# Gated block in raw Bass: head-cumulative attention, top-1 expert routing through DRAM slots, and a pipelined per-block expert MLP

A Trainium2 kernel in raw Bass, reviewed for correctness before it was run.

## The reference

~~~python
import numpy as np
import jax
import jax.numpy as jnp
def _softmax(x, axis=-1):
    return jax.nn.softmax(x, axis=axis)
def _gelu(x):
    return jax.nn.gelu(x, approximate=True)
def _silu(x):
    return jax.nn.silu(x)
def _sigmoid(x):
    return jax.nn.sigmoid(x)
def _layernorm(x, axis=-1, eps=1e-05):
    m = jnp.mean(x, axis=axis, keepdims=True)
    v = jnp.var(x, axis=axis, keepdims=True)
    return (x - m) / jnp.sqrt(v + eps)
def _scatter_add(tgt, idx, src, axis=0):
    return tgt.at[idx].add(src)
def _segment_sum(src, seg, n):
    return jax.ops.segment_sum(src, seg, n)
kernel_name = 'mk_flamingo_gated_d1_seqx_r8_bcef39'
def setup_inputs(seed: int=0):
    np.random.seed(seed)
    _w = jnp.asarray
    def _rec_inputs():
        import jax
        import jax.numpy as jnp
        _rk = jax.random.key(seed)
        x = 0.0001212 + 1 * jax.random.normal(jax.random.fold_in(_rk, 1), (8, 128, 128), jnp.float32)
        _lenS = 128 - jax.random.randint(jax.random.fold_in(_rk, 7), (8,), 0, max(1, 128 // 4) + 1, jnp.int32)
        _lenS2 = 128 - jax.random.randint(jax.random.fold_in(_rk, 8), (8,), 0, max(1, 128 // 4) + 1, jnp.int32)
        _ctx_1024P = jax.random.normal(jax.random.fold_in(_rk, 11), (8, 16, 128), jnp.float32)
        _ctx_1024c = jax.random.dirichlet(jax.random.fold_in(_rk, 511), 0.3 * jnp.ones((16,), jnp.float32), (8, 128))
        _ctx_1024t = jnp.einsum('bsk,bkd->bsd', _ctx_1024c, _ctx_1024P)
        _ctx_1024t = _ctx_1024t * jax.lax.rsqrt(jnp.mean(jnp.square(_ctx_1024t)) + 1e-12) * 0.953939
        ctx_1024 = -0.000125008 + 0.999885 * (_ctx_1024t + 0.3 * jax.random.normal(jax.random.fold_in(_rk, 611), (8, 128, 128), jnp.float32))
        _g = jax.random.normal(jax.random.fold_in(_rk, 9001), (2, 1), jnp.float32)
        _g = jnp.sign(_g) * jnp.maximum(jnp.abs(_g), 1.0) + (_g == 0) * 1.0
        g_xattn = _g[0]
        g_ffn = _g[1]
        return (x, ctx_1024, g_xattn, g_ffn)
    x, ctx_1024, g_xattn, g_ffn = _rec_inputs()
    def _L0_xattn_setup():
        import jax, jax.numpy as jnp
        import numpy as np
        B, L, D_MODEL, N_HEADS = (4, 1024, 128, 16)
        D_DEPTH = D_MODEL // N_HEADS
        def _split_heads(x):
            b, l, _ = x.shape
            return x.reshape(b, l, N_HEADS, D_DEPTH).transpose(0, 2, 1, 3)
        def _combine_heads(x):
            b, _, l, _ = x.shape
            return x.transpose(0, 2, 1, 3).reshape(b, l, D_MODEL)
        key = jax.random.key(seed)
        ks = jax.random.split(key, 8)
        s = 1.0 / np.sqrt(D_MODEL)
        return {'v': jax.random.normal(ks[0], (B, L, D_MODEL), dtype=jnp.float32), 'k': jax.random.normal(ks[1], (B, L, D_MODEL), dtype=jnp.float32), 'q': jax.random.normal(ks[2], (B, L, D_MODEL), dtype=jnp.float32), 'wq_w': jax.random.normal(ks[3], (D_MODEL, D_MODEL), dtype=jnp.float32) * s, 'wq_b': jnp.zeros((D_MODEL,), jnp.float32), 'wk_w': jax.random.normal(ks[4], (D_MODEL, D_MODEL), dtype=jnp.float32) * s, 'wk_b': jnp.zeros((D_MODEL,), jnp.float32), 'wv_w': jax.random.normal(ks[5], (D_MODEL, D_MODEL), dtype=jnp.float32) * s, 'wv_b': jnp.zeros((D_MODEL,), jnp.float32), 'wc_w': jax.random.normal(ks[6], (D_MODEL, D_MODEL), dtype=jnp.float32) * s, 'wc_b': jnp.zeros((D_MODEL,), jnp.float32)}
    _L0_xattn_all = _L0_xattn_setup()
    _L0_xattn_in = {k: v for k, v in _L0_xattn_all.items() if k in ('wq_w', 'wq_b', 'wk_w', 'wk_b', 'wv_w', 'wv_b', 'wc_w', 'wc_b')}
    del _L0_xattn_all
    def _L0_ffn_setup():
        import jax, jax.numpy as jnp
        import numpy as np
        B, S, D, E, F = (2, 256, 128, 8, 512)
        key = jax.random.key(seed)
        ks = jax.random.split(key, 4)
        return {'hidden_states': jax.random.normal(ks[0], (B, S, D), dtype=jnp.float32), 'Wr': jax.random.normal(ks[1], (D, E), dtype=jnp.float32) * (1.0 / np.sqrt(D)), 'W1': jax.random.normal(ks[2], (E, D, F), dtype=jnp.float32) * (1.0 / np.sqrt(D)), 'b1': jnp.zeros((E, F), dtype=jnp.float32), 'W2': jax.random.normal(ks[3], (E, F, D), dtype=jnp.float32) * (1.0 / np.sqrt(F)), 'b2': jnp.zeros((E, D), dtype=jnp.float32)}
    _L0_ffn_all = _L0_ffn_setup()
    _L0_ffn_in = {k: v for k, v in _L0_ffn_all.items() if k in ('Wr', 'W1', 'b1', 'W2', 'b2')}
    del _L0_ffn_all
    return {'x': x, 'ctx_1024': ctx_1024, 'g_xattn': g_xattn, 'g_ffn': g_ffn, 'L0_xattn_wq_w': _L0_xattn_in['wq_w'], 'L0_xattn_wq_b': _L0_xattn_in['wq_b'], 'L0_xattn_wk_w': _L0_xattn_in['wk_w'], 'L0_xattn_wk_b': _L0_xattn_in['wk_b'], 'L0_xattn_wv_w': _L0_xattn_in['wv_w'], 'L0_xattn_wv_b': _L0_xattn_in['wv_b'], 'L0_xattn_wc_w': _L0_xattn_in['wc_w'], 'L0_xattn_wc_b': _L0_xattn_in['wc_b'], 'L0_ffn_Wr': _L0_ffn_in['Wr'], 'L0_ffn_W1': _L0_ffn_in['W1'], 'L0_ffn_b1': _L0_ffn_in['b1'], 'L0_ffn_W2': _L0_ffn_in['W2'], 'L0_ffn_b2': _L0_ffn_in['b2']}
def reference(x, ctx_1024, g_xattn, g_ffn, L0_xattn_wq_w, L0_xattn_wq_b, L0_xattn_wk_w, L0_xattn_wk_b, L0_xattn_wv_w, L0_xattn_wv_b, L0_xattn_wc_w, L0_xattn_wc_b, L0_ffn_Wr, L0_ffn_W1, L0_ffn_b1, L0_ffn_W2, L0_ffn_b2):
    import jax
    import jax.numpy as jnp
    def _L0_xattn_ref(v, k, q, wq_w, wq_b, wk_w, wk_b, wv_w, wv_b, wc_w, wc_b):
        import jax, jax.numpy as jnp
        import numpy as np
        B, L, D_MODEL, N_HEADS = (4, 1024, 128, 16)
        D_DEPTH = D_MODEL // N_HEADS
        def _split_heads(x):
            b, l, _ = x.shape
            return x.reshape(b, l, N_HEADS, D_DEPTH).transpose(0, 2, 1, 3)
        def _combine_heads(x):
            b, _, l, _ = x.shape
            return x.transpose(0, 2, 1, 3).reshape(b, l, D_MODEL)
        q_heads = jax.nn.elu(_split_heads(q @ wq_w + wq_b)) + 1.0
        k_heads = jax.nn.elu(_split_heads(k @ wk_w + wk_b)) + 1.0
        v_heads = _split_heads(v @ wv_w + wv_b)
        k_cumsum = jnp.cumsum(k_heads, axis=1)
        attn_free = q_heads * (k_heads / k_cumsum) * v_heads
        return _combine_heads(attn_free) @ wc_w + wc_b
    def _L0_ffn_ref(hidden_states, Wr, W1, b1, W2, b2):
        import jax, jax.numpy as jnp
        import numpy as np
        B, S, D, E, F = (2, 256, 128, 8, 512)
        b, s, d = hidden_states.shape
        e = Wr.shape[1]
        x = hidden_states.reshape(b * s, d)
        router_logits = x @ Wr
        router_probs = jax.nn.softmax(router_logits, axis=-1)
        expert_idx = jnp.argmax(router_probs, axis=-1)
        p_max = jnp.max(router_probs, axis=-1, keepdims=True)
        def expert_mlp(w1, bb1, w2, bb2):
            h = jax.nn.gelu(x @ w1 + bb1, approximate=False)
            return h @ w2 + bb2
        outs = jax.vmap(expert_mlp)(W1, b1, W2, b2)
        onehot = jax.nn.one_hot(expert_idx, e, dtype=x.dtype)
        next_states = jnp.einsum('te,etd->td', onehot, outs)
        out = p_max * next_states
        return out.reshape(b, s, d)
    x = x + jnp.tanh(g_xattn[0]) * _L0_xattn_ref(ctx_1024, ctx_1024, _layernorm(x, axis=-1), L0_xattn_wq_w, L0_xattn_wq_b, L0_xattn_wk_w, L0_xattn_wk_b, L0_xattn_wv_w, L0_xattn_wv_b, L0_xattn_wc_w, L0_xattn_wc_b)
    x = x + jnp.tanh(g_ffn[0]) * _L0_ffn_ref(_layernorm(x, axis=-1), L0_ffn_Wr, L0_ffn_W1, L0_ffn_b1, L0_ffn_W2, L0_ffn_b2)
    return x
_drawn_inputs = setup_inputs
def setup_inputs(seed=0):
    import zlib
    import numpy as np
    out = dict(_drawn_inputs(seed))
    spreads = {'L0_xattn_wq_b': (0.0, 0.27),
     'L0_xattn_wk_b': (0.0, 0.34),
     'L0_xattn_wv_b': (0.0, 0.1),
     'L0_xattn_wc_b': (0.0, 0.1),
     'L0_ffn_b1': (0.0, 0.345),
     'L0_ffn_b2': (0.0, 0.1)}
    factors = {}
    for name, (base, spread) in spreads.items():
        noise = np.random.default_rng([zlib.crc32(name.encode()), seed]).standard_normal(out[name].shape)
        drawn = base * np.exp(spread * noise) if base else spread * noise
        out[name] = jnp.asarray(drawn.astype(out[name].dtype))
    for name, factor in factors.items():
        out[name] = (out[name] * factor).astype(out[name].dtype)
    return out
~~~

## The kernel

A first version; none has passed the check yet.

The kernel computes both gated residual steps on five hand-synchronised engines. Attention runs feature-major, so the cumulative sum over heads becomes one matmul with a mask. Tokens are then ranked by expert with counting matmuls, scattered as rows (data, mean, rstd, gate, token id) into 128-row expert blocks in DRAM, and read back. Fifteen blocks go through a two-deep pipeline of weight load, hidden matmul, Gelu, output matmul and residual, and each result is scattered to its token rows, with padding rows dropped by the bounds check.

~~~python
from contextlib import ExitStack
import concourse.bass as bass
from concourse import mybir
ALU = mybir.AluOpType
ACT = mybir.ActivationFunctionType
F32 = mybir.dt.float32
BF16 = mybir.dt.bfloat16
I32 = mybir.dt.int32
U32 = mybir.dt.uint32
AX_X = mybir.AxisListType.X
P = 128
HEADS = 16
EPS = 1e-5
NO_TOKEN = 65535
def gated_block_kernel(nc, x, ctx, g_xattn, g_ffn, wq, bq, wk, bk, wv, bv, wc, bc, wr, w1, b1, w2, b2, out):
    B, S, D = x.shape
    E, _, F = w1.shape
    T = B * S
    NT = T // P
    NH = 2
    TH = NT // NH
    W = TH * P
    FC = F // P
    BLOCKS = (T + E * (P - 1)) // P
    GROUPS = [(0, 4), (4, 8), (8, 12), (12, BLOCKS)]
    MU, RS, GATE, ID, ROW = D, D + 1, D + 2, D + 3, D + 4
    NB = F + D
    assert S == P and D == P and W == 512 and F == 512 and BLOCKS == 15 and E == 8
    x_rows = x.rearrange("b p d -> p b d")
    ctx_rows = ctx.rearrange("b p d -> p b d")
    out_rows = out.rearrange("b p d -> (b p) d")
    slots = nc.dram_tensor("slots", (BLOCKS * P, ROW), F32).ap()
    with ExitStack() as stack:
        def sb(name, shape, dt=F32):
            return stack.enter_context(nc.sbuf_tensor(name, shape, dt))
        def sem(name):
            return stack.enter_context(nc.semaphore(name))
        x_sb = sb("x_sb", [P, NT, D])
        c_sb = sb("c_sb", [P, NT, D])
        wq_sb, wk_sb, wv_sb, wc_sb = (sb(n, [P, D]) for n in ("wq_sb", "wk_sb", "wv_sb", "wc_sb"))
        wr_sb = sb("wr_sb", [P, E])
        bq_sb, bk_sb, bv_sb = (sb(n, [P, 1]) for n in ("bq_sb", "bk_sb", "bv_sb"))
        bc_sb = sb("bc_sb", [P, D])
        g_sb = sb("g_sb", [P, 2])
        be_sb = sb("be_sb", [E, NB])
        w2_sb = sb("w2_sb", [P, E, FC, D])
        diff = sb("diff", [P, P])
        ident = sb("ident", [P, P])
        diff_i = sb("diff_i", [P, P], I32)
        depth_diff = sb("depth_diff", [P, P], I32)
        same_depth = sb("same_depth", [P, P])
        minus_half = sb("minus_half", [P, TH])
        head_sum = sb("head_sum", [P, P])
        before = sb("before", [P, P], BF16)
        ones = sb("ones", [P, P], BF16)
        rev = sb("rev", [P, E])
        ediff = sb("ediff", [P, E, E])
        earlier = sb("earlier", [P, E, E])
        first_slot = sb("first_slot", [1, BLOCKS])
        no_rows = sb("no_rows", [P, BLOCKS * ROW], U32)
        stats = sb("stats", [P, NT, 6])
        mv = sb("mv", [P, NT, 2])
        xn = sb("xn", [P, NT, D])
        tg = sb("tg", [P, 2])
        xb = sb("xb", [P, NT, D])
        cT, xnT, kexp, krelu, qexp, qrelu, kf, qf, inv, share, qk, attn = (
            sb(n, [P, T]) for n in ("cT", "xnT", "kexp", "krelu", "qexp", "qrelu", "kf", "qf", "inv", "share", "qk", "attn"))
        rows = sb("rows", [P, NT, ROW])
        stats2 = sb("stats2", [P, NT, 6])
        xn2 = sb("xn2", [P, NT, D])
        xn2T = sb("xn2T", [P, T])
        logit = sb("logit", [P, NT, E])
        top = sb("top", [P, NT])
        below = sb("below", [P, NT, E])
        expo = sb("expo", [P, NT, E])
        total = sb("total", [P, NT])
        pmax = sb("pmax", [P, NT])
        hit = sb("hit", [P, NT, E])
        score = sb("score", [P, NT, E])
        best = sb("best", [P, NT])
        onehot = sb("onehot", [P, NT, E], BF16)
        padded = sb("padded", [P, E], I32)
        room = sb("room", [P, E], I32)
        eprod = sb("eprod", [P, E, E])
        base = sb("base", [P, E])
        stop_of = sb("stop_of", [1, E])
        passed = sb("passed", [1, BLOCKS, E])
        eb_f = sb("eb_f", [1, BLOCKS])
        eb = sb("eb", [1, BLOCKS], I32)
        place = sb("place", [P, NT, E])
        placed = sb("placed", [P, NT, E])
        pos_f = sb("pos_f", [P, NT])
        pos = sb("pos", [P, NT], I32)
        b_hi, b_mid, b_lo = (sb(n, [E, NB], BF16) for n in ("b_hi", "b_mid", "b_lo"))
        b_r1 = sb("b_r1", [E, NB])
        b_r2 = sb("b_r2", [E, NB])
        b_parts = sb("b_parts", [3, E, NB], BF16)
        slot_rows = sb("slot_rows", [P, BLOCKS, ROW])
        sx = sb("sx", [P, BLOCKS, D])
        sxT = sb("sxT", [P, BLOCKS, P])
        w1_sb = sb("w1_sb", [P, 2, F])
        hid = sb("hid", [P, 2, FC, P])
        res = sb("res", [P, BLOCKS, D])
        ps = [stack.enter_context(nc.psum_tensor(f"ps{i}", [P, 512], F32)) for i in range(8)]
        x_in = [sem(f"x_in{h}") for h in range(NH)]
        c_in = [sem(f"c_in{h}") for h in range(NH)]
        wk_in, wq_in, wv_in, g_in, bc_in, wc_in, wr_in, be_in, bparts_in, w2_in = (
            sem(n) for n in ("wk_in", "wq_in", "wv_in", "g_in", "bc_in", "wc_in", "wr_in", "be_in", "bparts_in", "w2_in"))
        slots_cleared, slots_written = sem("slots_cleared"), sem("slots_written")
        rows_in = [sem(f"rows_in{g}") for g in range(len(GROUPS))]
        w1_in = [sem("w1_in0"), sem("w1_in1")]
        stored = sem("stored")
        diff_made, ident_made, masks_made, ones_made, norow_made, ids_made, iotas_made = (
            sem(n) for n in ("diff_made", "ident_made", "masks_made", "ones_made", "norow_made", "ids_made", "iotas_made"))
        half_made, eps_done, eps2_done = sem("half_made"), sem("eps_done"), sem("eps2_done")
        inv_done = sem("inv_done")
        depth_made, earlier_made = sem("depth_made"), sem("earlier_made")
        (st_done, mv_done, rstd_done, xn_done, cT_ps, cT_done, xnT_ps, xnT_done, k_ps, q_ps, v_ps, sum_ps,
         k_act, q_act, kf_done, qf_done, share_done, qk_done, attn_done, tg_done, xb_done, y_ps, x1_done) = (
            sem(n) for n in ("st_done", "mv_done", "rstd_done", "xn_done", "cT_ps", "cT_done", "xnT_ps", "xnT_done",
                             "k_ps", "q_ps", "v_ps", "sum_ps", "k_act", "q_act", "kf_done", "qf_done",
                             "share_done", "qk_done", "attn_done", "tg_done", "xb_done", "y_ps", "x1_done"))
        (st2_done, mv2_done, rstd2_done, xn2_done, xn2T_ps, xn2T_done, logit_ps, logit_done, top_done, below_done,
         expo_done, total_done, pmax_done, gate_done, hit_done, score_done, best_done, onehot_done, count_ps,
         route_step, eb_done, place_done, pos_done) = (
            sem(n) for n in ("st2_done", "mv2_done", "rstd2_done", "xn2_done", "xn2T_ps", "xn2T_done", "logit_ps",
                             "logit_done", "top_done", "below_done", "expo_done", "total_done", "pmax_done",
                             "gate_done", "hit_done", "score_done", "best_done", "onehot_done", "count_ps",
                             "route_step", "eb_done", "place_done", "pos_done"))
        bsplit, sx_done, sxT_ps, sxT_done, h_ps, hid_done, e_ps, res_done = (
            sem(n) for n in ("bsplit", "sx_done", "sxT_ps", "sxT_done", "h_ps", "hid_done", "e_ps", "res_done"))
        block = stack.enter_context(nc.Block())
        @block.sync
        def _(sp):
            for h in range(NH):
                t = slice(h * TH, (h + 1) * TH)
                sp.dma_start(x_sb[:, t, :], x_rows[:, t, :]).then_inc(x_in[h], 16)
                sp.dma_start(c_sb[:, t, :], ctx_rows[:, t, :]).then_inc(c_in[h], 16)
            sp.dma_start(wc_sb[:], wc).then_inc(wc_in, 16)
            sp.dma_start(wr_sb[:], wr).then_inc(wr_in, 16)
            sp.wait_ge(norow_made, 1)
            sp.dma_start(slots.rearrange("(p b) r -> p (b r)", p=P),
                         no_rows[:].bitcast(F32)).then_inc(slots_cleared, 16)
            sp.wait_ge(bsplit, 5)
            for j, part in enumerate((b_hi, b_mid, b_lo)):
                sp.dma_start(b_parts[j:j + 1, :, :], part[:]).then_inc(bparts_in, 16)
            sp.dma_start(w2_sb[:], w2.rearrange("e (c p) d -> p e c d", p=P)).then_inc(w2_in, 16)
            sp.wait_ge(slots_written, 16 * NT)
            for g, (a, z) in enumerate(GROUPS):
                sp.dma_start(slot_rows[:, a:z, :],
                             slots[a * P:z * P, :].rearrange("(b p) r -> p b r", p=P)).then_inc(rows_in[g], 16)
            def load_w1(b, u, used):
                e = sp.value_load(eb[0:1, bass.ds(b, 1)], min_val=0, max_val=E - 1)
                if used is not None:
                    sp.wait_ge(h_ps, used)
                sp.dma_start(w1_sb[:, u, :], w1[bass.ds(e, 1), :, :].rearrange("o d f -> d (o f)")).then_inc(w1_in[u], 16)
            sp.wait_ge(eb_done, 1)
            load_w1(0, 0, None)
            load_w1(1, 1, None)
            with sp.Fori(1, BLOCKS // 2) as i:
                for u in range(2):
                    load_w1(2 * i + u, u, 2 * i + u - 1)
            load_w1(BLOCKS - 1, 0, BLOCKS - 2)
        @block.gpsimd
        def _(pool):
            pool.iota(diff[:], [[1, P]], base=P, channel_multiplier=-1,
                      allow_small_or_imprecise_dtypes=True).then_inc(diff_made, 1)
            pool.memset(minus_half[:], -0.5).then_inc(half_made, 1)
            pool.memset(no_rows[:], NO_TOKEN).then_inc(norow_made, 1)
            pool.memset(ones[:], 1.0).then_inc(ones_made, 1)
            pool.iota(rows[:, :, ID].bitcast(I32), [[P, NT]], base=0, channel_multiplier=1).then_inc(ids_made, 1)
            pool.iota(rev[:], [[-1, E]], base=E, channel_multiplier=0,
                      allow_small_or_imprecise_dtypes=True).then_inc(iotas_made, 1)
            pool.iota(ediff[:], [[1, E], [-1, E]], base=0, channel_multiplier=0,
                      allow_small_or_imprecise_dtypes=True).then_inc(iotas_made, 1)
            pool.iota(first_slot[:], [[P, BLOCKS]], base=0, channel_multiplier=0,
                      allow_small_or_imprecise_dtypes=True).then_inc(iotas_made, 1)
            def rstd(h, var, var_done, eps_done, done):
                pool.wait_ge(var_done, (h + 1) * TH)
                pool.tensor_scalar(var, var, EPS, None, ALU.add).then_inc(eps_done, 1)
                pool.wait_ge(eps_done, h + 1)
                pool.tensor_tensor(var, var, minus_half[:], ALU.pow).then_inc(done, 1)
            pool.wait_ge(half_made, 1)
            for h in range(NH):
                rstd(h, mv[:, h * TH:(h + 1) * TH, 1], mv_done, eps_done, rstd_done)
            for h in range(NH):
                s = slice(h * W, (h + 1) * W)
                pool.wait_ge(inv_done, h + 1)
                pool.wait_ge(kf_done, h + 1)
                pool.tensor_tensor(share[:, s], kf[:, s], inv[:, s], ALU.mult).then_inc(share_done, 1)
                pool.wait_ge(qf_done, h + 1)
                pool.wait_ge(share_done, h + 1)
                pool.tensor_tensor(qk[:, s], qf[:, s], share[:, s], ALU.mult).then_inc(qk_done, 1)
            for h in range(NH):
                rstd(h, rows[:, h * TH:(h + 1) * TH, RS], mv2_done, eps2_done, rstd2_done)
            pool.wait_ge(slots_cleared, 16)
            pool.wait_ge(ids_made, 1)
            pool.wait_ge(gate_done, 1)
            pool.wait_ge(pos_done, 1)
            for t in range(NT):
                pool.indirect_dma_start(
                    out=slots, out_offset=bass.IndirectOffsetOnAxis(ap=pos[:, t:t + 1].bitcast(U32), axis=0),
                    in_=rows[:, t, :], in_offset=None).then_inc(slots_written, 16)
            for b in range(BLOCKS):
                pool.wait_ge(res_done, b + 1)
                pool.indirect_dma_start(
                    out=out_rows,
                    out_offset=bass.IndirectOffsetOnAxis(ap=slot_rows[:, b, ID:ID + 1].bitcast(U32), axis=0),
                    in_=res[:, b, :], in_offset=None, bounds_check=T - 1, oob_is_err=False).then_inc(stored, 16)
            pool.wait_ge(stored, 16 * BLOCKS)
        @block.scalar
        def _(act):
            act.dma_start(wk_sb[:], wk).then_inc(wk_in, 16)
            act.dma_start(bk_sb[:], bk.rearrange("(d o) -> d o", o=1)).then_inc(wk_in, 16)
            act.dma_start(wq_sb[:], wq).then_inc(wq_in, 16)
            act.dma_start(bq_sb[:], bq.rearrange("(d o) -> d o", o=1)).then_inc(wq_in, 16)
            act.dma_start(wv_sb[:], wv).then_inc(wv_in, 16)
            act.dma_start(bv_sb[:], bv.rearrange("(d o) -> d o", o=1)).then_inc(wv_in, 16)
            act.dma_start(g_sb[:, 0:1], g_xattn.partition_broadcast(P)).then_inc(g_in, 16)
            act.dma_start(g_sb[:, 1:2], g_ffn.partition_broadcast(P)).then_inc(g_in, 16)
            act.dma_start(bc_sb[:], bc.partition_broadcast(P)).then_inc(bc_in, 16)
            act.dma_start(be_sb[:, 0:F], b1).then_inc(be_in, 16)
            act.dma_start(be_sb[:, F:NB], b2).then_inc(be_in, 16)
            act.wait_ge(g_in, 32)
            act.activation(tg[:], g_sb[:], ACT.Tanh).then_inc(tg_done, 1)
            for h in range(NH):
                s = slice(h * W, (h + 1) * W)
                act.wait_ge(cT_ps, h + 1)
                act.activation(cT[:, s], ps[4 * h][:], ACT.Copy).then_inc(cT_done, 1)
                act.wait_ge(k_ps, h + 1)
                act.wait_ge(wk_in, 32)
                act.activation(kexp[:, s], ps[4 * h + 2][:], ACT.Exp, bias=bk_sb[:]).then_inc(k_act, 1)
                act.activation(krelu[:, s], ps[4 * h + 2][:], ACT.Relu, bias=bk_sb[:]).then_inc(k_act, 1)
                act.wait_ge(q_ps, h + 1)
                act.wait_ge(wq_in, 32)
                act.activation(qexp[:, s], ps[4 * h + 3][:], ACT.Exp, bias=bq_sb[:]).then_inc(q_act, 1)
                act.activation(qrelu[:, s], ps[4 * h + 3][:], ACT.Relu, bias=bq_sb[:]).then_inc(q_act, 1)
            for h in range(NH):
                s = slice(h * W, (h + 1) * W)
                act.wait_ge(xn2T_ps, h + 1)
                act.activation(xn2T[:, s], ps[4 * h + 3][:], ACT.Copy).then_inc(xn2T_done, 1)
            act.wait_ge(below_done, 1)
            act.activation(expo[:], below[:], ACT.Exp).then_inc(expo_done, 1)
            for g, (a, z) in enumerate(GROUPS):
                act.wait_ge(sxT_ps, g + 1)
                act.activation(sxT[:, a:z, :], ps[4 + g][:, 0:(z - a) * P].rearrange("p (b s) -> p b s", s=P),
                               ACT.Copy).then_inc(sxT_done, 1)
            def gelu(b, u):
                act.wait_ge(h_ps, b + 1)
                act.activation(hid[:, u, :, :], ps[u][:].rearrange("p (c s) -> p c s", c=FC),
                               ACT.Gelu).then_inc(hid_done, 1)
            gelu(0, 0)
            gelu(1, 1)
            with act.Fori(1, BLOCKS // 2) as i:
                for u in range(2):
                    act.wait_ge(e_ps, 2 * i + u - 1)
                    gelu(2 * i + u, u)
            act.wait_ge(e_ps, BLOCKS - 2)
            gelu(BLOCKS - 1, 0)
        @block.vector
        def _(dve):
            dve.wait_ge(diff_made, 1)
            dve.tensor_scalar(ident[:], diff[:], float(P), None, ALU.is_equal).then_inc(ident_made, 1)
            dve.tensor_copy(diff_i[:], diff[:]).then_inc(depth_made, 1)
            dve.wait_ge(depth_made, 1)
            dve.tensor_scalar(depth_diff[:], diff_i[:], D // HEADS - 1, None, ALU.bitwise_and).then_inc(depth_made, 1)
            dve.wait_ge(depth_made, 2)
            dve.tensor_scalar(same_depth[:], depth_diff[:], 0.0, None, ALU.is_equal).then_inc(depth_made, 1)
            dve.tensor_scalar(before[:], diff[:], float(P), None, ALU.is_gt).then_inc(masks_made, 1)
            for h in range(NH):
                dve.wait_ge(x_in[h], 16)
                for t in range(h * TH, (h + 1) * TH):
                    dve.bn_stats(stats[:, t, :], x_sb[:, t, :]).then_inc(st_done, 1)
                for t in range(h * TH, (h + 1) * TH):
                    dve.wait_ge(st_done, t + 1)
                    dve.bn_aggr(mv[:, t, :], stats[:, t, :]).then_inc(mv_done, 1)
                ts = slice(h * TH, (h + 1) * TH)
                dve.wait_ge(rstd_done, h + 1)
                for t in range(h * TH, (h + 1) * TH):
                    last = dve.tensor_scalar(xn[:, t, :], x_sb[:, t, :], mv[:, t, 0:1], mv[:, t, 1:2],
                                             ALU.subtract, ALU.mult)
                last.then_inc(xn_done, 1)
            dve.wait_ge(depth_made, 3)
            dve.scalar_tensor_tensor(head_sum[:], diff[:], float(P), same_depth[:], ALU.is_ge, ALU.mult).then_inc(masks_made, 1)
            dve.wait_ge(tg_done, 1)
            dve.wait_ge(bc_in, 16)
            for h in range(NH):
                ts = slice(h * TH, (h + 1) * TH)
                s = slice(h * W, (h + 1) * W)
                A, Bk, C = ps[4 * h], ps[4 * h + 1], ps[4 * h + 2]
                dve.wait_ge(xnT_ps, h + 1)
                dve.tensor_copy(xnT[:, s], Bk[:]).then_inc(xnT_done, 1)
                dve.scalar_tensor_tensor(xb[:, ts, :], bc_sb[:].unsqueeze(1).broadcast_to([P, TH, D]), tg[:, 0:1],
                                         x_sb[:, ts, :], ALU.mult, ALU.add).then_inc(xb_done, 1)
                dve.wait_ge(k_act, 2 * h + 2)
                dve.scalar_tensor_tensor(kf[:, s], kexp[:, s], 1.0, krelu[:, s], ALU.min, ALU.add).then_inc(kf_done, 1)
                dve.wait_ge(q_act, 2 * h + 2)
                dve.scalar_tensor_tensor(qf[:, s], qexp[:, s], 1.0, qrelu[:, s], ALU.min, ALU.add).then_inc(qf_done, 1)
            for h in range(NH):
                dve.wait_ge(sum_ps, h + 1)
                dve.reciprocal(inv[:, h * W:(h + 1) * W], ps[4 * h + 1][:]).then_inc(inv_done, 1)
            dve.wait_ge(wv_in, 32)
            for h in range(NH):
                ts = slice(h * TH, (h + 1) * TH)
                s = slice(h * W, (h + 1) * W)
                A, Bk, C = ps[4 * h], ps[4 * h + 1], ps[4 * h + 2]
                dve.wait_ge(v_ps, h + 1)
                dve.wait_ge(qk_done, h + 1)
                dve.scalar_tensor_tensor(attn[:, s], A[:], bv_sb[:], qk[:, s], ALU.add, ALU.mult).then_inc(attn_done, 1)
            for h in range(NH):
                ts = slice(h * TH, (h + 1) * TH)
                C = ps[4 * h + 2]
                dve.wait_ge(y_ps, h + 1)
                dve.wait_ge(xb_done, h + 1)
                dve.scalar_tensor_tensor(rows[:, ts, 0:D], C[:].rearrange("p (t d) -> p t d", d=D), tg[:, 0:1],
                                         xb[:, ts, :], ALU.mult, ALU.add).then_inc(x1_done, 1)
                dve.wait_ge(x1_done, h + 1)
                for t in range(h * TH, (h + 1) * TH):
                    dve.bn_stats(stats2[:, t, :], rows[:, t, 0:D]).then_inc(st2_done, 1)
                for t in range(h * TH, (h + 1) * TH):
                    dve.wait_ge(st2_done, t + 1)
                    dve.bn_aggr(rows[:, t, MU:MU + 2], stats2[:, t, :]).then_inc(mv2_done, 1)
                dve.wait_ge(rstd2_done, h + 1)
                for t in range(h * TH, (h + 1) * TH):
                    last = dve.tensor_scalar(xn2[:, t, :], rows[:, t, 0:D], rows[:, t, MU:MU + 1], rows[:, t, RS:RS + 1],
                                             ALU.subtract, ALU.mult)
                last.then_inc(xn2_done, 1)
            dve.wait_ge(be_in, 32)
            dve.tensor_copy(b_hi[:], be_sb[:]).then_inc(bsplit, 1)
            dve.wait_ge(bsplit, 1)
            dve.tensor_tensor(b_r1[:], be_sb[:], b_hi[:], ALU.subtract).then_inc(bsplit, 1)
            dve.wait_ge(bsplit, 2)
            dve.tensor_copy(b_mid[:], b_r1[:]).then_inc(bsplit, 1)
            dve.wait_ge(bsplit, 3)
            dve.tensor_tensor(b_r2[:], b_r1[:], b_mid[:], ALU.subtract).then_inc(bsplit, 1)
            dve.wait_ge(bsplit, 4)
            dve.tensor_copy(b_lo[:], b_r2[:]).then_inc(bsplit, 1)
            dve.wait_ge(iotas_made, 3)
            dve.tensor_scalar(earlier[:], ediff[:], 0.0, None, ALU.is_gt).then_inc(earlier_made, 1)
            te = [P, NT, E]
            for h in range(NH):
                dve.wait_ge(logit_ps, h + 1)
                dve.tensor_copy(logit[:, h * TH:(h + 1) * TH, :],
                                ps[4 * h][:, 0:TH * E].rearrange("p (t e) -> p t e", e=E)).then_inc(logit_done, 1)
            dve.wait_ge(logit_done, NH)
            dve.reduce_max(top[:], logit[:], AX_X).then_inc(top_done, 1)
            dve.wait_ge(top_done, 1)
            dve.tensor_tensor(hit[:], logit[:], top[:].unsqueeze(2).broadcast_to(te), ALU.is_equal).then_inc(hit_done, 1)
            dve.tensor_tensor(below[:], logit[:], top[:].unsqueeze(2).broadcast_to(te), ALU.subtract).then_inc(below_done, 1)
            dve.wait_ge(hit_done, 1)
            dve.tensor_tensor(score[:], hit[:], rev[:].unsqueeze(1).broadcast_to(te), ALU.mult).then_inc(score_done, 1)
            dve.wait_ge(score_done, 1)
            dve.reduce_max(best[:], score[:], AX_X).then_inc(best_done, 1)
            dve.wait_ge(best_done, 1)
            dve.tensor_tensor(onehot[:], score[:], best[:].unsqueeze(2).broadcast_to(te), ALU.is_equal).then_inc(onehot_done, 1)
            dve.wait_ge(expo_done, 1)
            dve.reduce_sum(total[:], expo[:], AX_X).then_inc(total_done, 1)
            dve.wait_ge(total_done, 1)
            dve.reciprocal(pmax[:], total[:]).then_inc(pmax_done, 1)
            dve.wait_ge(pmax_done, 1)
            dve.tensor_scalar(rows[:, :, GATE], pmax[:], tg[:, 1:2], None, ALU.mult).then_inc(gate_done, 1)
            rank, many = ps[1][:, 0:NT * E], ps[1][:, NT * E:NT * E + E]
            dve.wait_ge(count_ps, 1)
            dve.tensor_scalar(padded[:], many, float(P - 1), None, ALU.add).then_inc(route_step, 1)
            dve.wait_ge(route_step, 1)
            dve.tensor_scalar(room[:], padded[:], 7, 7, ALU.logical_shift_right, ALU.logical_shift_left).then_inc(route_step, 1)
            dve.wait_ge(route_step, 2)
            dve.wait_ge(earlier_made, 1)
            dve.tensor_tensor(eprod[:], earlier[:], room[:].unsqueeze(1).broadcast_to([P, E, E]), ALU.mult).then_inc(route_step, 1)
            dve.wait_ge(route_step, 3)
            dve.reduce_sum(base[:], eprod[:], AX_X).then_inc(route_step, 1)
            dve.wait_ge(route_step, 4)
            dve.tensor_tensor(place[:], rank.rearrange("p (t e) -> p t e", e=E),
                              base[:].unsqueeze(1).broadcast_to(te), ALU.add).then_inc(route_step, 1)
            dve.wait_ge(route_step, 5)
            dve.tensor_tensor(placed[:], place[:], onehot[:], ALU.mult).then_inc(route_step, 1)
            dve.wait_ge(route_step, 6)
            dve.reduce_sum(pos_f[:], placed[:], AX_X).then_inc(route_step, 1)
            dve.wait_ge(route_step, 7)
            dve.tensor_copy(pos[:], pos_f[:]).then_inc(pos_done, 1)
            be = [1, BLOCKS, E]
            dve.tensor_tensor(stop_of[:], base[0:1, :], room[0:1, :], ALU.add).then_inc(route_step, 1)
            dve.wait_ge(route_step, 8)
            dve.tensor_tensor(passed[:], stop_of[:].unsqueeze(1).broadcast_to(be),
                              first_slot[:].unsqueeze(2).broadcast_to(be), ALU.is_le).then_inc(route_step, 1)
            dve.wait_ge(route_step, 9)
            dve.reduce_sum(eb_f[:], passed[:], AX_X).then_inc(route_step, 1)
            dve.wait_ge(route_step, 10)
            dve.tensor_scalar(eb[:], eb_f[:], float(E - 1), None, ALU.min).then_inc(eb_done, 1)
            for g, (a, z) in enumerate(GROUPS):
                dve.wait_ge(rows_in[g], 16)
                for b in range(a, z):
                    last = dve.tensor_scalar(sx[:, b, :], slot_rows[:, b, 0:D], slot_rows[:, b, MU:MU + 1],
                                             slot_rows[:, b, RS:RS + 1], ALU.subtract, ALU.mult)
                last.then_inc(sx_done, 1)
            def residual(b, u):
                dve.wait_ge(e_ps, b + 1)
                dve.scalar_tensor_tensor(res[:, bass.ds(b, 1), :].rearrange("p o d -> p (o d)"), ps[2 + u][:, 0:D],
                                         slot_rows[:, bass.ds(b, 1), GATE],
                                         slot_rows[:, bass.ds(b, 1), 0:D].rearrange("p o d -> p (o d)"),
                                         ALU.mult, ALU.add).then_inc(res_done, 1)
            with dve.Fori(0, BLOCKS // 2) as i:
                for u in range(2):
                    residual(2 * i + u, u)
            residual(BLOCKS - 1, 0)
        @block.tensor
        def _(pe):
            def turn(dst, src):
                return pe.transpose(dst, src, ident[:])
            pe.wait_ge(ident_made, 1)
            for h in range(NH):
                A, Bk, C, Q = (ps[4 * h + j] for j in range(4))
                s = slice(h * W, (h + 1) * W)
                pe.wait_ge(c_in[h], 16)
                for t in range(TH):
                    mm = turn(A[:, t * P:(t + 1) * P], c_sb[:, h * TH + t, :])
                mm.then_inc(cT_ps, 1)
                pe.wait_ge(xn_done, h + 1)
                for t in range(TH):
                    mm = turn(Bk[:, t * P:(t + 1) * P], xn[:, h * TH + t, :])
                mm.then_inc(xnT_ps, 1)
                pe.wait_ge(cT_done, h + 1)
                pe.wait_ge(wk_in, 32)
                pe.matmul(C[:], wk_sb[:], cT[:, s], start=True, stop=True).then_inc(k_ps, 1)
                pe.wait_ge(xnT_done, h + 1)
                pe.wait_ge(wq_in, 32)
                pe.matmul(Q[:], wq_sb[:], xnT[:, s], start=True, stop=True).then_inc(q_ps, 1)
                pe.wait_ge(wv_in, 32)
                pe.matmul(A[:], wv_sb[:], cT[:, s], start=True, stop=True).then_inc(v_ps, 1)
            pe.wait_ge(masks_made, 2)
            for h in range(NH):
                s = slice(h * W, (h + 1) * W)
                pe.wait_ge(kf_done, h + 1)
                pe.matmul(ps[4 * h + 1][:], head_sum[:], kf[:, s], start=True, stop=True).then_inc(sum_ps, 1)
            pe.wait_ge(wc_in, 16)
            for h in range(NH):
                pe.wait_ge(attn_done, h + 1)
                for t in range(TH):
                    mm = pe.matmul(ps[4 * h + 2][:, t * P:(t + 1) * P], attn[:, (h * TH + t) * P:(h * TH + t + 1) * P],
                                   wc_sb[:], start=True, stop=True)
                mm.then_inc(y_ps, 1)
            pe.wait_ge(wr_in, 16)
            for h in range(NH):
                pe.wait_ge(xn2_done, h + 1)
                for t in range(TH):
                    mm = turn(ps[4 * h + 3][:, t * P:(t + 1) * P], xn2[:, h * TH + t, :])
                mm.then_inc(xn2T_ps, 1)
                pe.wait_ge(xn2T_done, h + 1)
                for t in range(TH):
                    mm = pe.matmul(ps[4 * h][:, t * E:(t + 1) * E], xn2T[:, (h * TH + t) * P:(h * TH + t + 1) * P],
                                   wr_sb[:], start=True, stop=True)
                mm.then_inc(logit_ps, 1)
            pe.wait_ge(ones_made, 1)
            pe.wait_ge(onehot_done, 1)
            R = ps[1]
            pe.matmul(R[:, 0:NT * E], before[:], onehot[:], start=True, stop=True)
            for t in range(NT - 1):
                later = NT - 1 - t
                pe.matmul(R[:, (t + 1) * E:NT * E].rearrange("p (t e) -> p t e", e=E), ones[:],
                          onehot[:, t:t + 1, :].broadcast_to([P, later, E]),
                          start=False, stop=True, skip_group_check=True)
            for t in range(NT):
                mm = pe.matmul(R[:, NT * E:NT * E + E], ones[:], onehot[:, t, :], start=(t == 0), stop=(t == NT - 1))
            mm.then_inc(count_ps, 1)
            for g, (a, z) in enumerate(GROUPS):
                pe.wait_ge(sx_done, g + 1)
                for b in range(a, z):
                    mm = turn(ps[4 + g][:, (b - a) * P:(b - a + 1) * P], sx[:, b, :])
                mm.then_inc(sxT_ps, 1)
            def hidden(b, u, nth):
                e = pe.value_load(eb[0:1, bass.ds(b, 1)], min_val=0, max_val=E - 1)
                pe.wait_ge(w1_in[u], 16 * nth)
                for c in range(FC):
                    to = ps[u][:, c * P:(c + 1) * P]
                    pe.matmul(to, b_parts[:, bass.ds(e, 1), c * P:(c + 1) * P].rearrange("k o f -> k (o f)"),
                              ones[0:3, :], start=True, stop=False)
                    mm = pe.matmul(to, w1_sb[:, u, c * P:(c + 1) * P],
                                   sxT[:, bass.ds(b, 1), :].rearrange("p o s -> p (o s)"), start=False, stop=True)
                mm.then_inc(h_ps, 1)
            def result(b, u, read):
                e = pe.value_load(eb[0:1, bass.ds(b, 1)], min_val=0, max_val=E - 1)
                to = ps[2 + u][:, 0:D]
                if read is not None:
                    pe.wait_ge(res_done, read)
                pe.matmul(to, ones[0:3, :], b_parts[:, bass.ds(e, 1), F:NB].rearrange("k o f -> k (o f)"),
                          start=True, stop=False)
                pe.wait_ge(hid_done, b + 1)
                for c in range(FC):
                    mm = pe.matmul(to, hid[:, u, c, :], w2_sb[:, bass.ds(e, 1), c, :].rearrange("p o d -> p (o d)"),
                                   start=False, stop=(c == FC - 1))
                mm.then_inc(e_ps, 1)
            pe.wait_ge(eb_done, 1)
            pe.wait_ge(bparts_in, 48)
            pe.wait_ge(w2_in, 16)
            pe.wait_ge(sxT_done, len(GROUPS))
            hidden(0, 0, 1)
            hidden(1, 1, 1)
            result(0, 0, None)
            hidden(2, 0, 2)
            result(1, 1, None)
            with pe.Fori(1, BLOCKS // 2) as i:
                hidden(2 * i + 1, 1, i + 1)
                result(2 * i, 0, 2 * i - 1)
                hidden(2 * i + 2, 0, i + 2)
                result(2 * i + 1, 1, 2 * i)
            result(BLOCKS - 1, 0, BLOCKS - 2)
_INS = ['x', 'ctx_1024', 'g_xattn', 'g_ffn', 'L0_xattn_wq_w', 'L0_xattn_wq_b', 'L0_xattn_wk_w', 'L0_xattn_wk_b',
        'L0_xattn_wv_w', 'L0_xattn_wv_b', 'L0_xattn_wc_w', 'L0_xattn_wc_b', 'L0_ffn_Wr', 'L0_ffn_W1', 'L0_ffn_b1',
        'L0_ffn_W2', 'L0_ffn_b2']
_OUTS = [((8, 128, 128), 'float32')]
def kernel(**inputs):
    import numpy as _np
    import concourse.bacc as _bacc
    from concourse import mybir as _mybir
    from concourse.bass_utils import run_bass_kernel_spmd as _run
    nc = _bacc.Bacc("TRN2", target_bir_lowering=False, num_devices=1)
    arrays, args = {}, []
    for name in _INS:
        a = _np.ascontiguousarray(inputs[name])
        arrays[f"in_{name}_dram"] = a
        args.append(nc.dram_tensor(f"in_{name}_dram", a.shape, _mybir.dt.from_np(a.dtype), kind="ExternalInput").ap())
    for i, (shape, dtype) in enumerate(_OUTS):
        dt = _mybir.dt.from_np(_np.dtype(dtype))
        args.append(nc.dram_tensor(f"out_{i}_dram", shape, dt, kind="ExternalOutput").ap())
    gated_block_kernel(nc, *args)
    r = _run(nc, [arrays], core_ids=[0])
    return r.results[0]["out_0_dram"]
~~~

## The check

The check is the build for the chip, then a run in the instruction-level simulator with its race detector on. The run must end, and the outputs must be finite and agree with the reference within bounds. The ways it can end:

A. it passes
B. a data race: two accesses to the same memory (SBUF, PSUM or DRAM) that nothing orders, a PSUM bank conflict among them
C. a semaphore race: a wait that different increments can meet, or an increment or clear that is not ordered with a wait and can change what the wait sees
D. deadlock or hang: instructions wait on each other for ever, whether the build finds the cycle, the simulator stops, or the run times out
E. NaN or inf turns up in an output or on the way
F. wrong values: finite, but they differ from the reference by more than the check allows
G. a read of memory that was never written or still holds another tile's data, or an access out of bounds
H. the build refuses the kernel: no space, an operand or instruction that the hardware rules do not allow, or a check of the builder such as low-precision accumulation
I. the chip stops the program with an error

## The review, before the run

**Block pipeline, trip by trip.**
- `w1_sb[:, u]`: `load_w1(2 * i + u, u, 2 * i + u - 1)` waits until `h_ps` shows block b-2 finished. That hidden pass had already waited on its own load, so each `w1_in[u]` has one DMA in flight. The PE waits `16 * nth` with nth 1, 2, then i+1 and i+2, reaching 7 for block 13 and 8 for block 14. Both match the loads issued.
- `ps[u]`: `hidden(b)` follows `result(b-2)` in PE order. That result waited `hid_done >= b-1`, so the Gelu read is over.
- `hid[:, u]`: Gelu of block b waits `e_ps >= b-1`, so `result(b-2)` has finished.
- `ps[2 + u]`: `result(2 * i, 0, 2 * i - 1)` and `result(2 * i + 1, 1, 2 * i)` wait for the residual of block b-2. The tail uses 13.
- No cycle: each wait points to an earlier block or an earlier pipeline stage.

**PSUM bank reuse.**
- `ps[4h]` goes from cT to v (`cT_done`), then to logits (`attn_done`), then to sxT or hidden.
- `ps[4h+1]` goes from xnT to head sums (`xnT_done`). Bank 1 then takes the ranks, behind `onehot_done`, and hidden, behind `eb_done`, after `place` has read it.
- `ps[4h+2]` and `ps[4h+3]` are covered by the `k_act`/`q_act` → `kf`/`qf` → `qk` → `attn_done` chain, then by `xn2_done` and `xn2T_done`.
- No two engines share a bank unordered.

**Written bits.** The first rank matmul starts over columns 0–63. The `ones` matmuls then add with `start=False`. The count group's start at column 64 clears bits, not data (the Trainium skill, "PSUM — Partial Sum Buffer"), and the ranks accumulate no further. The four hidden chunks run one after another, so each chunk closes before the next start.

**Same-engine read-after-write.** These have waits: `depth_made`, `st_done`, `eps_done`, `x1_done`, `bsplit` 1–4, `route_step` 1–10 and `share_done`. `stop_of` makes the eighth `route_step` increment, `passed` the ninth and `eb_f` the tenth, as waited.

**DMA semaphores shared by several transfers** that can be in flight together are waited only at their totals: 32 for weight and bias pairs, 48 for `bparts_in`, `16 * NT` and `16 * BLOCKS`.

**DRAM slots.** The clear precedes the scatters (`slots_cleared`). Reads follow all eight (`slots_written`). Padding holds 65535, a tiny finite float, and its id exceeds T-1, so the row is dropped. The most blocks needed is 2040 // 128 = 15. Positions are unique, so unordered scatters never touch the same row. All 132 columns of `rows` are written.

**Maths.**
- `diff >= 128` with `diff & 7 == 0` selects same-depth features at or before the output, which is the cumulative sum over heads.
- min(exp, 1) + relu equals elu + 1.
- `rev` makes argmax take the first tie.
- The gate is tanh(g_ffn) / sum(exp(l - max)).
- The three bf16 bias parts restore nearly all of fp32.
- w2's `(c p)` split matches the hidden chunks.

**Space.** About 170 KB per partition is used, against roughly 208 KiB. The eight PSUM tensors fill eight banks. About 90 semaphores are used, of the 256 on the core, of which some are reserved.

**Least trusted.** `sp.dma_start(b_parts[j:j + 1, :, :], part[:])` pairs shape [1, 8, 640] with [8, 640]. The element count and order agree, and only the destination's dim 0 steps partitions, so the bytes land correctly. A builder that insists on equal ranks would refuse it. Next come the register-addressed operands inside `Fori`, such as the scalar pointer `slot_rows[:, bass.ds(b, 1), GATE]`, and `ALU.pow` on the Pool. A detector that widened indirect scatters to the whole tensor would also complain, though the actual rows are disjoint.

Chances: A 0.70, B 0.06, C 0.02, D 0.03, E 0.01, F 0.04, G 0.02, H 0.11, I 0.01.

Forecast: A

## The result

The version passed the check.

## Why

The passing run shows that the race detector, the simulator and the value check all accepted this version. No earlier try and no run with a part left out is shown, so the line-by-line reasons below come from reading.

**Two-deep expert pipeline.**
- `load_w1(2 * i + u, u, 2 * i + u - 1)` refills a `w1_sb` slot only once `h_ps` is at least b-1, so hidden block b-2 is finished. That pass had waited on its own load, so each `w1_in[u]` has one DMA in flight.
- Slot 0 gets eight loads and its last wait is `16 * 8`. Slot 1 gets seven and ends at `16 * 7`.
- In PE order `result(0, 0, None)` stands before `hidden(2, 0, 2)`, and it waits `hid_done` 1, so Gelu has read `ps[0]` before it is overwritten. The loop keeps that order. Swapping those two lines would leave the overwrite of `ps[0]` unordered against the Gelu read (not run).
- `act.wait_ge(e_ps, 2 * i + u - 1)` protects `hid`. The third argument of `result(2 * i, 0, 2 * i - 1)` protects `ps[2 + u]`. One less in that argument would let the next writer into `ps[2 + u]` a block early (not run). Gelu's `e_ps` wait is also backed by PE order: Gelu waits for `hidden(b)`, and `hidden(b)` stands after `result(b-2)`.

**Accumulation inside shared banks.**
- In `hidden`, the four column chunks of `ps[u]` run one after another, bias matmul and then weight matmul. A start clears written-bits over the whole bank on each 32-partition quadrant its output touches. On the chip, issuing all four bias matmuls first would have cleared the bits of chunks 0 to 2, and their weight matmuls would have overwritten the bias (not run).
- The rank group follows the same rule. All `start=False` additions to columns 0–63 come before the count group starts at column 64. Moving the counts between them would have replaced partial ranks instead of adding to them (not run).

**Routing through DRAM.**
- `sp.dma_start(slots.rearrange(...))` clears the slots, and the Pool waits `slots_cleared` 16 before it scatters. The row loads wait `16 * NT`, the full total of eight scatters sharing `slots_written`. A smaller total could have passed with rows missing.
- The padded rooms sum to at most 1024 + 8 * 127 = 2040 and are multiples of 128, so 15 blocks suffice and every position is inside `slots`.
- Unused rows hold the integer 65535, a tiny finite float, so their arithmetic stays finite. `bounds_check=T - 1, oob_is_err=False` drops them at the final scatter. Without the clear, those rows would have been memory never written.

**Progress of the front half.** SP waits `bsplit` 5, then `slots_written`, then `eb_done`. The vector engine needs nothing from SP's later transfers before those points. It needs `rows_in` only after it has incremented `eb_done`, and the scatters need only `pos_done` and earlier steps.

**One increment for several instructions.** `last.then_inc(xn_done, 1)` stands for four vector instructions. It relies on the vector engine finishing them in order, which the detector accepted.

**Maths.** `diff >= 128` with zero low three bits selects the same depth in this and earlier heads. `min(exp, 1) + relu` is elu + 1. `rev` gives the first index on a tie, as argmax does.

The evidence does not settle the numerical margin, how close any two router logits come, or whether the detector compares indirect scatters row by row or has another rule for them.

## On a chip

Nothing shown says whether the chip's Exp, Tanh and Gelu table values and its matmul rounding are the same as the simulator's; the Trainium skill's "ScalarE: Activation LUTs" says the tables are built to error budgets, not fp32-exact. A small shift upstream could also change the expert chosen for a token with nearly tied logits; that follows from the code's exact comparison with `top`, and nothing shown measures how near the ties are. Nothing shown covers `ALU.pow` on the Pool on silicon.

## The review in hindsight

The forecast was right. The deciding step was counting the pipeline with real block numbers: the waits on `h_ps`, `hid_done`, `e_ps` and `res_done` each against block b-2, and the `w1_in` totals 7 and 8 against the loads issued. The note that the four hidden chunks close one after another also settled the riskiest bank-sharing question.

The place it trusted least, `b_parts[j:j + 1, :, :]` against `part[:]`, was accepted by the build, as were the register-addressed operands and `ALU.pow`. Its 0.11 on a refusal reflected rules that could not be read off the code.

Two closures were thinner than the rest. "No cycle" was argued only for the expert pipeline; the path where SP stops at `bsplit`, `slots_written` and `eb_done` was not followed. The groups that signal only through `last.then_inc` were not mentioned, although `xn`, `xn2` and `sx` all depend on in-order completion there. Neither gap changed the outcome.

## What to carry to other kernels

In a pipeline with two slots, write down for each buffer which earlier block must be finished before reuse, and check the semaphore threshold for the prologue, one general trip and the tail. Where several accumulation groups share a PSUM bank, check the order of starts: a start clears the written-bits of the whole bank on each 32-partition quadrant its output touches, so a group there must make its last addition before another start is issued. Where several DMAs that can be in flight together share a semaphore, wait for their total; `w1_in[u]` can be waited at each multiple of 16 because it has one load in flight at a time.
